# A change to a kernel

A Trainium2 kernel in raw Bass. Each change is traced through the code before it is run; then its result is given, and at the end why.

## The inputs

From the reference program:

~~~python
kernel_name = 'mk_gnn_resnorm_d1_gnn_r8_23a17b'
~~~

The reference program's inputs, by name, type and shape:

~~~text
x: float32 [12500, 160]
src: int32 [400000]
dst: int32 [400000]
edge_attr_4: float32 [400000, 4]
edge_attr_64: float32 [400000, 64]
node_vec1: float32 [12500, 1]
L0_gnn_lin1_ws: float32 [64, 64]
L0_gnn_lin1_wv: float32 [32, 32]
L0_gnn_fc_w1: float32 [64, 64]
L0_gnn_fc_w2: float32 [64, 224]
L0_gnn_sc_ws: float32 [64, 96]
L0_gnn_sc_wv: float32 [32, 32]
L0_gnn_lin2_ws: float32 [96, 96]
L0_gnn_lin2_wv: float32 [128, 32]
~~~

## The kernel

This version passes the check below. Parts that the changes do not touch are left out, as marked.

~~~python
from contextlib import ExitStack
import numpy as np
import concourse.bass as bass
from concourse import mybir
F32 = mybir.dt.float32
I32 = mybir.dt.int32
ALU = mybir.AluOpType
ACT = mybir.ActivationFunctionType
AX = mybir.AxisListType
ds = bass.ds
P = 128
N, E = 12500, 400000
S, V, HID = 64, 32, 64
F = S + 3 * V
SO = S + V
WN = 2 * S + 3 * V
PW = 2 * S + 9 * V
K4 = 4
AW = F
TW = AW - P
EPS = 1e-5
TILES = E // P
GT = 5
GROUPS = TILES // GT
PAIRS = GROUPS // 2
W = 32
GE = GT * P
CH = GE // 2
# ... lines 29 to 37 stand in the diff
    [(P_W3, 5, 1, 0)],
    [(P_W2, 2, 1, 0), (P_W5 + 32, 3, 1, 64)],
# ... lines 40 to 48 left out
    start, blocks, step, _ = piece
# ... lines 50 to 53 left out
def setup_block(nc, io, m):
    with ExitStack() as ctx:
        def sb(name, shape, dt=F32):
            return ctx.enter_context(nc.sbuf_tensor(name, shape, dt))
        def sem(name):
            return ctx.enter_context(nc.semaphore(name))
        xs = sb("xs", [S, 2, CB * P])
        xv = sb("xv", [3 * V, 2, CB * P])
# ... lines 62 to 67 left out
        ones = sb("ones", [P, P])
# ... lines 69 to 76 left out
        stage_s1 = sb("stage_s1", [P, SO])
        stage_w4 = sb("stage_w4", [P, SO])
# ... lines 79 to 86 stand in the diff
        psa = ctx.enter_context(nc.psum_tensor("psa", [P, 512], F32))
        psf = ctx.enter_context(nc.psum_tensor("psf", [P, 512], F32))
# ... lines 89 to 91 left out
        s_iota = sem("iotas_made")
# ... lines 93 to 101 left out
        s_badn = sem("misses_counted")
# ... lines 103 to 107 left out
        chunks = NBLK // CB
        rest = N - chunks * CB * P
        block = ctx.enter_context(nc.Block())
        n_w = 0
        @block.sync
        def _(sp):
# ... lines 114 to 150 left out
            with sp.Fori(1, chunks // 2) as i:
                for c in range(2):
                    sp.wait_ge(s_hps, CB * (2 * i + c - 1))
                    sp.sem_inc(s_tick, 1)
                    load_x(c, (2 * i + c) * (CB * P), CB * P)
            sp.wait_ge(s_hps, CB * (chunks - 1))
            load_x(0, chunks * CB * P, rest)
            for c in range(2):
                sp.wait_ge(s_hout[c], 16 * (chunks // 2 + (2 if c == 0 else 0)))
            sp.wait_ge(s_edge, 48)
        @block.gpsimd
        def _(pool):
# ... lines 163 to 168 stand in the diff
            step = [0]
            def then(ins):
                ins.then_inc(s_dve, 1)
                step[0] += 1
# ... lines 173 to 185 stand in the diff
            for k in range(K4):
                for b in range(K4):
                    r = slice(W * b, W * b + W)
                    if b == k:
                        last = nc.vector.tensor_copy(m.shift[r, k, :], iot4[r, k, :])
# ... lines 191 to 231 left out
            then(nc.vector.tensor_tensor(local, m.dst[:].rearrange("p (g t) -> p g t", t=GT),
                                         baseb[:].unsqueeze(2).to_broadcast([P, GROUPS, GT]), ALU.subtract))
# ... lines 234 to 240 stand in the diff
            nc.vector.tensor_scalar(bad[:, 3:4], ext[:, 3:4], 0.0, None, ALU.is_lt)
# ... lines 242 to 248 stand in the diff
        def _(pe):
            pe.wait_ge(s_id, 1)
            pe.wait_ge(s_node, 32)
            nc.tensor.transpose(psa[:, 0:NBLK], arow[:], m.ident[0:NBLK, 0:NBLK]).then_inc(s_at, 1)
# ... lines 253 to 271 left out
            nc.tensor.matmul(psb[:, 0, 0:half], ones[0:1, :], basef[:, 0:half], start=True, stop=True)
            nc.tensor.matmul(psb[:, 1, 0:GROUPS - half], ones[0:1, :], basef[:, half:GROUPS],
# ... lines 274 to 280 stand in the diff
            def chunk(c, i, first):
                if not first:
                    act.wait_ge(s_hout[c], 16 * i)
                for b in range(CB):
                    if b % 2 == 0:
                        act.wait_ge(s_hps, CB * (2 * i + c) + b + 2)
                        act.sem_inc(s_tick, 1)
                    nc.scalar.activation(hrow[:, c, b, :], psh[c][:, b // 2, F * (b % 2):F * (b % 2) + F], ACT.Copy,
                                         scale=m.a[:, ds((2 * i + c) * CB + b, 1)]).then_inc(s_hcp, 1)
                act.wait_ge(s_hcp, CB * (2 * i + c + 1))
                act.dma_start(m.h[ds((2 * i + c) * (CB * P), CB * P), :].rearrange("(b p) f -> p b f", p=P),
                              hrow[:, c, :, :]).then_inc(s_hout[c], 16)
            for c in range(2):
                chunk(c, 0, True)
            with act.Fori(1, chunks // 2) as i:
                for c in range(2):
                    chunk(c, i, False)
            act.wait_ge(s_hout[0], 16 * (chunks // 2))
            done = CB * chunks
            for b, width in enumerate([P, LASTN]):
                act.wait_ge(s_hps, done + 2)
                nc.scalar.activation(hrow[0:width, 0, b, :], psh[0][0:width, 0, F * b:F * b + F], ACT.Copy,
                                     scale=m.a[0:width, done + b:done + b + 1]).then_inc(s_hcp, 1)
# ... lines 304 to 310 stand in the diff
        def sem(name):
            return ctx.enter_context(nc.semaphore(name))
        es = sb("es", [P, 2, CH])
        hid = sb("hid", [P, 2 * CH])
        idx = sb("idx", [P, 2 * GT], I32)
        rows = sb("rows", [P, 2 * GT, F])
        prod = sb("prod", [P, 2 * GT, PW])
# ... lines 318 to 323 stand in the diff
        nbefore = sb("nbefore", [P, 2])
        rowf = sb("rowf", [P, 2])
# ... lines 326 to 334 stand in the diff
        w_ready = sem("w_ready")
        half_done = sem("half_done")
        idx_ready = sem("idx_ready")
        idx_seen = sem("idx_seen")
        loads_seen = sem("loads_seen")
        row_loaded = [sem(f"row_loaded{j}") for j in range(2 * GT)]
        hot_ready = sem("hot_ready")
        prod_ready = sem("prod_ready")
# ... lines 343 to 362 left out
        g_added = sem("g_added")
        block = ctx.enter_context(nc.Block())
        def weigh(out, w, row):
            w543 = w[:, S:S + 3 * V].rearrange("p (w c) -> p w c", w=3)
            nc_out = out[:, P_W5:P_W1].rearrange("p (w i c) -> p w i c", w=3, i=3)
            ev = row[:, S:F].rearrange("p (i c) -> p i c", i=3)
            return nc.vector.tensor_tensor(nc_out, w543.unsqueeze(2).to_broadcast([P, 3, 3, V]),
                                           ev.unsqueeze(1).to_broadcast([P, 3, 3, V]), ALU.mult)
# ... lines 371 to 375 left out
        def weigh_scalars(out, w, row, n):
            return nc.vector.tensor_tensor(two_runs(out, P_W2, P_W1, n), two_runs(w, 0, S + 3 * V, n),
# ... lines 378 to 384 stand in the diff
                    sp.sem_inc(loads_seen, 1)
                for g in range(halves):
                    sp.dma_start(es[S * g:S * g + S, c, :],
                                 io["esT"][:, ds(i * (2 * GE) + g * GE + c * CH, CH)]).then_inc(es_loaded[c], 16)
            def store(g, i, first=False):
                at = sp.value_load(m.base[0:1, ds(2 * i + g, 1)], min_val=0, max_val=N - 1)
                sp.wait_ge(agg_copied, 2 * i + g + 1)
                sp.sem_inc(loads_seen, 1)
# ... lines 393 to 396 left out
                sp.sem_inc(loads_seen, 1)
                window = m.agg[ds(at, W), :]
                sp.dma_start(window[:, 0:K4 * P].rearrange("n (k c) -> k n c", k=K4),
# ... lines 400 to 405 stand in the diff
                for c in range(2):
                    load(c, 1, 2, True)
                for c in range(2):
# ... lines 409 to 419 stand in the diff
                    store(0, i)
                    store(1, i)
# ... lines 422 to 427 stand in the diff
                    sp.dma_start(m.agg[ds(b * P, P), :], gsum[:]).then_inc(g_cleared, 16)
                sp.wait_ge(g_cleared, 16 * (AGG_ROWS // P))
                def tile(t, first):
                    if not first:
                        sp.wait_ge(g_added, 16 * t)
                        sp.sem_inc(loads_seen, 1)
                    sp.dma_start(es[0:S, 0, 0:P], io["esT"][:, ds(t * P, P)]).then_inc(g_es, 16)
                    sp.dma_start(dstrow[:], io["dst"][ds(t, 1), :].to_broadcast([P, P])).then_inc(g_dst, 16)
# ... lines 436 to 444 stand in the diff
                        pool.wait_ge(idx_ready, 2 * i + j // GT + 1)
                        pool.sem_inc(idx_seen, 1)
                    nc.gpsimd.indirect_dma_start(
                        out=rows[:, j, :], out_offset=None, in_=m.h,
                        in_offset=bass.IndirectOffsetOnAxis(ap=idx[:, j:j + 1], axis=0)).then_inc(row_loaded[j], 16)
            with pool.If(miss == 0):
                with pool.Fori(0, PAIRS) as i:
                    gather(i, 2 * GT)
                gather(PAIRS, GT)
            with pool.Else():
                with pool.Fori(0, TILES) as t:
                    pool.wait_ge(g_idx, t + 1)
                    pool.sem_inc(g_seen, 1)
                    nc.gpsimd.indirect_dma_start(
                        out=rows[:, 0, :], out_offset=None, in_=m.h,
                        in_offset=bass.IndirectOffsetOnAxis(ap=idx[:, 0:1], axis=0)).then_inc(g_rows, 16)
                    pool.wait_ge(g_copy, t + 1)
                    pool.sem_inc(g_seen, 1)
                    nc.gpsimd.indirect_dma_start(
                        out=m.agg, out_offset=bass.IndirectOffsetOnAxis(ap=row[:, 0:1], axis=0),
# ... lines 465 to 471 stand in the diff
                    act.wait_ge(w_ready, free)
                r = slice(0, S * halves)
                nc.scalar.activation(hid[r, CH * c:CH * c + CH], psh[r, 0:CH], ACT.Silu,
                                     scale=HID ** -0.5).then_inc(hid_ready, 1)
            def copy_out(g, i, free):
                act.wait_ge(group_summed, 2 * i + g + 1)
# ... lines 478 to 483 stand in the diff
                for c in range(2):
# ... lines 485 to 501 stand in the diff
                    nc.scalar.activation(hid[0:S, 0:P], psh[0:S, 0:P], ACT.Silu,
                                         scale=HID ** -0.5).then_inc(g_act, 1)
                    act.wait_ge(g_sum, t + 1)
                    for h, bank in enumerate(psg):
                        sums = bank[:, 0:2 * AW].rearrange("p (k c) -> p k c", k=2)
                        whole = gsum[:, 2 * P * h:2 * P * h + 2 * P].rearrange("p (k c) -> p k c", k=2)
                        apart = gsum[:, K4 * P + 2 * TW * h:K4 * P + 2 * TW * h + 2 * TW].rearrange("p (k c) -> p k c", k=2)
# ... lines 509 to 517 stand in the diff
            def shift_matrix(g, i):
                return nc.vector.tensor_tensor(
# ... lines 520 to 522 left out
            def products(i, first, tiles, following):
                if not first:
                    dve.wait_ge(prod_ready, DUOS * i)
# ... lines 526 to 529 left out
                for d in range((tiles + 1) // 2):
# ... lines 531 to 537 left out
                    if not first:
                        dve.wait_ge(duo_summed, DUOS * (i - 1) + d + 1)
# ... lines 540 to 543 left out
                    nc.vector.tensor_tensor(
                        sel[:, t, :, :], hot[:, t, :].unsqueeze(2).to_broadcast([P, n, K4, W]),
                        m.e4[:, ds(i * (2 * GT) + 2 * d, n), :].unsqueeze(3).to_broadcast([P, n, K4, W]), ALU.mult)
                    dve.wait_ge(w_ready, DUOS * i + d + 1)
# ... lines 548 to 567 stand in the diff
                with dve.Fori(0, TILES) as t:
                    step = [0]
                    def then(ins):
                        ins.then_inc(g_step, 1)
                        step[0] += 1
                        dve.wait_ge(g_step, t * STEPS + step[0])
# ... lines 574 to 585 left out
                        nc.vector.tensor_tensor(gsel[:, k, :], same[:], m.e4[:, ds(t, 1), k].to_broadcast([P, P]), ALU.mult)
                    dve.wait_ge(g_w, t + 1)
# ... lines 588 to 596 stand in the diff
                    pe.wait_ge(hid_ready, 2 * i + c)
# ... lines 598 to 605 stand in the diff
                    r = slice(S * (j // GT), S * (j // GT) + S)
                    col = P * (j % GT)
# ... lines 608 to 614 stand in the diff
                last_tile = min(2 * d + 2, tiles) - 1
                for j in range(2 * d, last_tile + 1):
# ... lines 617 to 627 left out
                    if j % GT == GT - 1:
# ... lines 629 to 635 left out
                        ins.then_inc(group_summed, 1)
            def iteration(i, first, second, following):
                for d in range(DUOS):
                    weights(d, i, 2 * GT, first)
                    if d in (1, 4) and following:
                        hidden(d // 4, i + 1, following, True)
                    if d >= 2:
# ... lines 643 to 654 stand in the diff
                sums(3, PAIRS - 1, 2 * GT, False)
                weights(1, PAIRS, GT, False)
                sums(4, PAIRS - 1, 2 * GT, False)
# ... lines 658 to 663 stand in the diff
                    nc.tensor.matmul(psh[:, 0:P], m.fc1[0:S, :], es[0:S, 0, 0:P], start=True, stop=True).then_inc(g_hid, 1)
                    pe.wait_ge(g_act, t + 1)
                    nc.tensor.matmul(psw[0][:, 0, :], hid[0:S, 0:P], m.fc2[0:S, :], start=True, stop=True).then_inc(g_w, 1)
                    pe.wait_ge(g_prod, t + 1)
                    for k in range(K4):
                        for piece in PICK[k]:
                            at = AW * (k % 2) + piece[3]
                            ins = nc.tensor.matmul(psg[k // 2][:, at:at + 32 * piece[1]], gsel[:, k, :],
# ... lines 672 to 905 stand in the diff
            return ctx.enter_context(nc.sbuf_tensor(name, shape, dt))
        m = Shared()
        m.h = nc.dram_tensor("h_table", (N, F), F32).ap()
        m.agg = nc.dram_tensor("agg_table", (AGG_ROWS, K4 * AW), F32).ap()
        m.src = sb("src_cols", [P, TILES], I32)
        m.dst = sb("dst_cols", [P, TILES], I32)
        m.local = sb("dst_in_window", [P, TILES])
        m.e4 = sb("e4_cols", [P, TILES, K4])
        m.base = sb("window_base", [1, GROUPS], I32)
        m.delta = sb("window_step", [P, GROUPS])
# ... lines 916 to 921 stand in the diff
        m.shift = sb("shift", [P, K4, W])
        m.spare = sb("spare", [P, 1], I32)
        m.fc1 = sb("fc1", [P, P])
        m.fc2 = sb("fc2", [P, WN])
        m.mscs = sb("mscs", [S, SO])
        m.mscv = sb("mscv", [3 * V, 3 * V])
        m.m0 = sb("m0", [P, 2 * SO])
        m.m4 = sb("m4", [P, SO])
# ... lines 930 to 937 stand in the diff
    from concourse.bass_utils import run_bass_kernel_spmd
    x, src, dst = np.asarray(x), np.asarray(src), np.asarray(dst)
    e4, es = np.asarray(edge_attr_4), np.asarray(edge_attr_64)
    xT = np.concatenate([x[:, :S].T, x[:, S:].reshape(N, V, 3).transpose(2, 1, 0).reshape(3 * V, N)])
# ... lines 942 to 950 left out
    io, launch = {}, {}
# ... lines 952 to 954 left out
        io[name] = nc.dram_tensor(f"in_{name}", a.shape, mybir.dt.from_np(a.dtype), kind="ExternalInput").ap()
# ... lines 956 to 958 left out
~~~

## The check

Each version is built for the chip and then run in the instruction-level simulator with its race detector on. The run must end, and the outputs must be finite and agree with the reference within bounds. A version can fail by a data race, a semaphore race, a deadlock, NaN or inf, wrong values, a read of memory that it has not written, or a refusal by the build. The simulator fills memory that was never written with NaN and refuses most reads of bytes that still belong to an earlier tile. The race detector takes semaphore waits and drains, with what follows from them, as order. Queue order serves between TensorE's matmuls and transposes, except in the row-tile case below; on another engine it does not order a compute instruction's write after an earlier compute instruction's read, whatever the distance. It also counts as data races, when nothing orders them, two engines on one PSUM bank and 32-partition quadrant, reads included; two matmuls from different row tiles of one tiling mode into one bank and quadrant; and two Pool instructions in which different Q7 cores both read or both write the same 16 partitions, the cores being counted from each operand's start partition. A wait on an engine's compute instruction covers its earlier compute instructions. Most reads of SBUF or PSUM bytes last written under another tensor's name are refused, padding included.

## Change 1, to the kernel above

~~~diff
--- before.py
+++ after.py
@@ -29,9 +29,12 @@
 DUOS = 5
 NBLK = (N + P - 1) // P
 LASTN = N - (NBLK - 1) * P
+LEAD = 25
+CYCLES = (PAIRS - 1 - LEAD) // 3
 CB = 4
 AGG_ROWS = 99 * P
 SPARE = N + W
+BANK = [0, 1, 2, 0, 1]
 P_W2, P_W5, P_W4, P_W3, P_W1 = 0, 64, 160, 256, 352
 W_ORDER = [(64, 64), (192, 32), (160, 32), (128, 32), (0, 64)]
 PICK = [
@@ -79,8 +82,10 @@
         basef = sb("basef", [1, GROUPS])
         baseb = sb("baseb", [P, GROUPS])
         delta = sb("delta", [P, GROUPS])
-        ext = sb("ext", [P, 4])
-        bad = sb("bad", [P, 6])
+        ext = sb("ext", [P, 5])
+        bad = sb("bad", [P, 7])
+        ends = sb("ends", [P, CYCLES], I32)
+        past = sb("past_ends", [P, CYCLES])
         badn = sb("badn", [1, 1])
         psh = [ctx.enter_context(nc.psum_tensor(f"psh{i}", [P, 2, 512], F32)) for i in range(2)]
         psb = ctx.enter_context(nc.psum_tensor("psb", [P, 2, 512], F32))
@@ -163,6 +168,7 @@
             nc.gpsimd.iota(iot[:], pattern=[[1, P]], base=0, channel_multiplier=-1).then_inc(s_iota, 1)
             nc.gpsimd.iota(iot4[:], pattern=[[-W, K4], [-1, W]], base=0, channel_multiplier=1).then_inc(s_iota, 1)
             nc.gpsimd.iota(iotw[:], pattern=[[1, W]], base=0, channel_multiplier=0).then_inc(s_iota, 1)
+            nc.gpsimd.iota(ends[:], pattern=[[P, CYCLES]], base=P, channel_multiplier=0).then_inc(s_iota, 1)
             nc.gpsimd.iota(m.spare[:], pattern=[[1, 1]], base=SPARE, channel_multiplier=1).then_inc(s_iota, 1)
         @block.vector
         def _(dve):
@@ -173,13 +179,14 @@
                 dve.wait_ge(s_dve, step[0])
             then(nc.vector.memset(m.fc1[:], 0.0))
             nc.vector.memset(arow[:], 0.0).then_inc(s_zero, 1)
-            dve.wait_ge(s_iota, 4)
+            dve.wait_ge(s_iota, 5)
             then(nc.vector.tensor_copy(iotf[:], iot[:]))
             then(nc.vector.tensor_scalar(m.ident[:], iotf[:], 0.0, None, ALU.is_equal))
             nc.vector.tensor_scalar(m.earlier[:], iotf[:], 0.0, None, ALU.is_lt).then_inc(s_id, 1)
             nc.vector.tensor_copy(m.win[:], iotw[:])
             nc.vector.memset(m.mv[:], 0.0)
             nc.vector.memset(m.m0[:], 0.0)
+            nc.vector.memset(m.eps[:], EPS)
             nc.vector.memset(m.mscv[:], 0.0)
             nc.vector.memset(lw1v[:], 0.0)
             then(nc.vector.memset(ones[:], 1.0))
@@ -234,7 +241,11 @@
             nc.vector.tensor_reduce(ext[:, 0:1], m.local[:], AX.X, ALU.max)
             nc.vector.tensor_reduce(ext[:, 1:2], m.local[:], AX.X, ALU.min)
             nc.vector.tensor_reduce(ext[:, 2:3], m.delta[:], AX.X, ALU.max)
-            then(nc.vector.tensor_reduce(ext[:, 3:4], m.delta[:], AX.X, ALU.min))
+            nc.vector.tensor_reduce(ext[:, 3:4], m.delta[:], AX.X, ALU.min)
+            final = 2 * (LEAD - 1)
+            then(nc.vector.tensor_tensor(past[:], baseb[:, final:final + 6 * (CYCLES - 1) + 1:6], ends[:], ALU.subtract))
+            then(nc.vector.tensor_reduce(ext[:, 4:5], past[:], AX.X, ALU.min))
+            nc.vector.tensor_scalar(bad[:, 6:7], ext[:, 4:5], 0.0, None, ALU.is_lt)
             nc.vector.tensor_scalar(bad[:, 0:1], ext[:, 0:1], float(W - 1), None, ALU.is_gt)
             nc.vector.tensor_scalar(bad[:, 1:2], ext[:, 1:2], 0.0, None, ALU.is_lt)
             nc.vector.tensor_scalar(bad[:, 2:3], ext[:, 2:3], float(W), None, ALU.is_gt)
@@ -242,7 +253,7 @@
             nc.vector.tensor_scalar(bad[:, 4:5], baseb[:, 0:1], 0.0, None, ALU.is_gt)
             nc.vector.tensor_scalar(bad[:, 5:6], baseb[:, GROUPS - 1:GROUPS], float(N - W), None, ALU.is_lt).then_inc(s_bad, 1)
             dve.wait_ge(s_badn, 1)
-            then(nc.vector.tensor_reduce(badn[:], psf[0:1, 0:6], AX.X, ALU.add))
+            then(nc.vector.tensor_reduce(badn[:], psf[0:1, 0:7], AX.X, ALU.add))
             then(nc.vector.tensor_copy(m.misses[:], badn[:]))
             nc.vector.memset(m.aggsb[:], 0.0)
         @block.tensor
@@ -274,7 +285,7 @@
                              start=True, stop=True).then_inc(s_bb, 1)
             chunk(0, chunks // 2, [P, LASTN], True)
             pe.wait_ge(s_bad, 1)
-            nc.tensor.matmul(psf[0:1, 0:6], ones[:, 0:1], bad[:], start=True, stop=True).then_inc(s_badn, 1)
+            nc.tensor.matmul(psf[0:1, 0:7], ones[:, 0:1], bad[:], start=True, stop=True).then_inc(s_badn, 1)
         @block.scalar
         def _(act):
             act.wait_ge(s_a, 1)
@@ -304,7 +315,7 @@
             act.wait_ge(s_hcp, done + 2)
             act.dma_start(m.h[done * P:done * P + P, :], hrow[:, 0, 0, :]).then_inc(s_hout[0], 16)
             act.dma_start(m.h[done * P + P:N, :], hrow[0:LASTN, 0, 1, :]).then_inc(s_hout[0], 16)
-def edge_block(nc, io, m):
+def main_block(nc, io, m):
     with ExitStack() as ctx:
         def sb(name, shape, dt=F32):
             return ctx.enter_context(nc.sbuf_tensor(name, shape, dt))
@@ -318,6 +329,19 @@
         hot = sb("hot", [P, 2 * GT, W])
         sel = sb("sel", [P, 2 * GT, K4, W])
         carry = sb("carry", [P, 2, K4, W])
+        xs = sb("xs_block", [S, P])
+        xv = sb("xv_block", [3 * V, P])
+        xr = sb("x_block", [P, F])
+        ag = sb("agg_block", [P, K4 * AW])
+        turned = sb("turned", [P, K4 + 1, P])
+        act_s = sb("act_s", [P, S])
+        tanh_g = sb("tanh_g", [P, V])
+        gate = sb("gate", [P, V])
+        stats = sb("stats", [P, 6])
+        moments = sb("moments", [P, 2])
+        std = sb("std", [P, 2])
+        y = sb("y", [P, F])
+        normed = sb("normed", [P, F])
         dstrow = sb("dstrow", [P, P], I32)
         same = sb("same", [P, P])
         before = sb("before", [P, P])
@@ -326,9 +350,22 @@
         row = sb("row", [P, 1], I32)
         gsel = sb("gsel", [P, K4, P])
         gsum = sb("gsum", [P, K4 * AW])
-        psw = [ctx.enter_context(nc.psum_tensor(f"psw{d}", [P, 2, WN], F32)) for d in range(DUOS)]
+        psw = [ctx.enter_context(nc.psum_tensor(f"psw{d}", [P, 2, WN], F32)) for d in range(3)]
         psh = ctx.enter_context(nc.psum_tensor("psx", [P, 512], F32))
         psg = [ctx.enter_context(nc.psum_tensor(f"psg{g}", [P, 512], F32)) for g in range(2)]
+        pst = [ctx.enter_context(nc.psum_tensor(f"pst{s}", [P, 512], F32)) for s in range(2)]
+        n_in = sem("n_in")
+        n_turned = sem("n_turned")
+        n_copied = sem("n_copied")
+        n_lin = sem("n_lin")
+        n_act = sem("n_act")
+        n_step = sem("n_step")
+        n_mixed = sem("n_mixed")
+        n_std = sem("n_std")
+        n_rstd = sem("n_rstd")
+        n_norm = sem("n_norm")
+        n_out = sem("n_out")
+        n_tick = sem("n_tick")
         es_loaded = [sem(f"es_loaded{c}") for c in range(2)]
         hid_summed = sem("hid_summed")
         hid_ready = sem("hid_ready")
@@ -378,7 +415,7 @@
                                            row[:, :, 0:S].unsqueeze(2).to_broadcast([P, n, 2, S]), ALU.mult)
         @block.sync
         def _(sp):
-            miss = sp.value_load(m.misses[0:1, 0:1], min_val=0, max_val=6 * P)
+            miss = sp.value_load(m.misses[0:1, 0:1], min_val=0, max_val=7 * P)
             def load(c, i, halves, free):
                 if free:
                     sp.wait_ge(hid_summed, 2 * (i - 1) + c + 1)
@@ -400,6 +437,19 @@
                              m.aggsb[:, g, 0:P]).then_inc(agg_stored[g], 16)
                 sp.dma_start(window[:, K4 * P:K4 * AW].rearrange("n (k c) -> k n c", k=K4),
                              m.aggsb[:, g, P:AW]).then_inc(agg_stored[g], 16)
+            def node_load(j, first=False, width=P):
+                if not first:
+                    sp.wait_ge(n_mixed, j)
+                    sp.sem_inc(loads_seen, 1)
+                r = ds(j * P, width)
+                sp.dma_start(ag[0:width, :], m.agg[r, :]).then_inc(n_in, 16)
+                sp.dma_start(xr[0:width, :], io["x"][r, :]).then_inc(n_in, 16)
+                sp.dma_start(xs[:, 0:width], io["xT"][0:S, r]).then_inc(n_in, 16)
+                sp.dma_start(xv[:, 0:width], io["xT"][S:F, r]).then_inc(n_in, 16)
+            def node_store(j, width=P):
+                sp.wait_ge(n_norm, j + 1)
+                sp.sem_inc(loads_seen, 1)
+                sp.dma_start(io["out"][ds(j * P, width), :], normed[0:width, :]).then_inc(n_out, 16)
             with sp.If(miss == 0):
                 for c in range(2):
                     load(c, 0, 2, False)
@@ -409,11 +459,25 @@
                     load(c, 2, 2, True)
                 store(0, 0, True)
                 store(1, 0)
-                with sp.Fori(2, PAIRS - 1) as i:
+                def pair(i):
                     for c in range(2):
                         load(c, i + 1, 2, True)
                     store(0, i - 1)
                     store(1, i - 1)
+                def cycle(j, first):
+                    pair(j * 3 + LEAD)
+                    node_load(j, first)
+                    pair(j * 3 + LEAD + 1)
+                    pair(j * 3 + LEAD + 2)
+                    if not first:
+                        node_store(j - 1)
+                with sp.Fori(2, LEAD) as i:
+                    pair(i)
+                cycle(0, True)
+                with sp.Fori(1, CYCLES) as j:
+                    cycle(j, False)
+                for i in range(LEAD + 3 * CYCLES, PAIRS - 1):
+                    pair(i)
                 for c in range(2):
                     load(c, PAIRS, 1, True)
                 for i in range(PAIRS - 2, PAIRS):
@@ -422,6 +486,9 @@
                 store(0, PAIRS)
                 sp.wait_ge(agg_stored[0], 32 * (PAIRS + 1))
                 sp.wait_ge(agg_stored[1], 32 * PAIRS)
+                for j in range(CYCLES, NBLK):
+                    node_load(j, width=P if j < NBLK - 1 else LASTN)
+                    node_store(j - 1)
             with sp.Else():
                 sp.wait_ge(g_zero, 1)
                 with sp.Fori(0, AGG_ROWS // P) as b:
@@ -436,9 +503,18 @@
                 tile(0, True)
                 with sp.Fori(1, TILES) as t:
                     tile(t, False)
+                sp.wait_ge(g_added, 16 * TILES)
+                node_load(0, True)
+                with sp.Fori(1, NBLK - 1) as j:
+                    node_load(j)
+                    node_store(j - 1)
+                node_load(NBLK - 1, width=LASTN)
+                node_store(NBLK - 2)
+            node_store(NBLK - 1, LASTN)
+            sp.wait_ge(n_out, 16 * NBLK)
         @block.gpsimd
         def _(pool):
-            miss = pool.value_load(m.misses[0:1, 0:1], min_val=0, max_val=6 * P)
+            miss = pool.value_load(m.misses[0:1, 0:1], min_val=0, max_val=7 * P)
             def gather(i, tiles):
                 for j in range(tiles):
                     if j % GT == 0:
@@ -465,7 +541,7 @@
                         in_=gsum[:], in_offset=None, compute_op=ALU.add).then_inc(g_added, 16)
         @block.scalar
         def _(act):
-            miss = act.value_load(m.misses[0:1, 0:1], min_val=0, max_val=6 * P)
+            miss = act.value_load(m.misses[0:1, 0:1], min_val=0, max_val=7 * P)
             def activate(c, i, halves, free):
                 act.wait_ge(hid_summed, 2 * i + c + 1)
                 if free is not None:
@@ -478,6 +554,21 @@
                 if free:
                     act.wait_ge(agg_stored[g], 32 * i)
                 nc.scalar.activation(m.aggsb[:, g, :], psg[g][:, 0:AW], ACT.Copy).then_inc(agg_copied, 1)
+            def node_copy(j, width=P):
+                act.wait_ge(n_turned, j + 1)
+                whole = pst[0][:].rearrange("p (q n) -> p q n", q=K4)[:, :, 0:width]
+                nc.scalar.activation(turned[:, 0:K4, 0:width], whole, ACT.Copy)
+                nc.scalar.activation(turned[:, K4, 0:width], pst[1][:, 0:width], ACT.Copy).then_inc(n_copied, 1)
+            def node_gates(j, width=P):
+                act.wait_ge(n_lin, j + 1)
+                act.sem_inc(n_tick, 1)
+                r = slice(0, width)
+                nc.scalar.activation(act_s[r, :], pst[1][r, 0:S], ACT.Silu, scale=m.a[r, ds(j, 1)])
+                nc.scalar.activation(tanh_g[r, :], pst[1][r, S:SO], ACT.Tanh, scale=m.ahalf[r, ds(j, 1)]).then_inc(n_act, 1)
+            def node_std(j, width=P):
+                act.wait_ge(n_mixed, j + 1)
+                r = slice(0, width)
+                nc.scalar.activation(std[r, 0:1], moments[r, 1:2], ACT.Sqrt, bias=m.eps[r, :]).then_inc(n_std, 1)
             with act.If(miss == 0):
                 for c in range(2):
                     activate(c, 0, 2, None)
@@ -485,17 +576,39 @@
                     activate(c, 1, 2, DUOS - 1 + c)
                 copy_out(0, 0, False)
                 copy_out(1, 0, False)
-                with act.Fori(1, PAIRS - 1) as i:
+                def pair(i):
                     for c in range(2):
                         activate(c, i + 1, 2, DUOS * i + DUOS - 1 + c)
                     copy_out(0, i, True)
                     copy_out(1, i, True)
+                def cycle(j, first):
+                    if not first:
+                        node_gates(j - 1)
+                    pair(j * 3 + LEAD)
+                    if not first:
+                        node_std(j - 1)
+                    pair(j * 3 + LEAD + 1)
+                    node_copy(j)
+                    pair(j * 3 + LEAD + 2)
+                with act.Fori(1, LEAD) as i:
+                    pair(i)
+                cycle(0, True)
+                with act.Fori(1, CYCLES) as j:
+                    cycle(j, False)
+                node_gates(CYCLES - 1)
+                node_std(CYCLES - 1)
+                for i in range(LEAD + 3 * CYCLES, PAIRS - 1):
+                    pair(i)
                 last = PAIRS - 1
                 for c in range(2):
                     activate(c, PAIRS, 1, DUOS * last + DUOS - 1 + c)
                 copy_out(0, last, True)
                 copy_out(1, last, True)
                 copy_out(0, PAIRS, True)
+                for j in range(CYCLES, NBLK - 1):
+                    node_copy(j)
+                    node_gates(j)
+                    node_std(j)
             with act.Else():
                 with act.Fori(0, TILES) as t:
                     act.wait_ge(g_hid, t + 1)
@@ -509,9 +622,16 @@
                         nc.scalar.activation(whole, sums[:, :, 0:P], ACT.Copy)
                         ins = nc.scalar.activation(apart, sums[:, :, P:AW], ACT.Copy)
                     ins.then_inc(g_copy, 1)
+                with act.Fori(0, NBLK - 1) as j:
+                    node_copy(j)
+                    node_gates(j)
+                    node_std(j)
+            node_copy(NBLK - 1, LASTN)
+            node_gates(NBLK - 1, LASTN)
+            node_std(NBLK - 1, LASTN)
         @block.vector
         def _(dve):
-            miss = dve.value_load(m.misses[0:1, 0:1], min_val=0, max_val=6 * P)
+            miss = dve.value_load(m.misses[0:1, 0:1], min_val=0, max_val=7 * P)
             def indices(half, i):
                 return nc.vector.tensor_copy(idx[:, GT * half:GT * half + GT],
                                              m.src[:, ds(i * (2 * GT) + GT * half, GT)])
@@ -548,20 +668,69 @@
                     for j in range(2 * d, 2 * d + n):
                         dve.wait_ge(row_loaded[j], 16 * (i + 1))
                     for j in range(2 * d, 2 * d + n):
-                        weigh(prod[:, j, :], psw[d][:, j % 2, :], rows[:, j, :])
-                    weigh_scalars(prod[:, t, :], psw[d][:, 0:n, :], rows[:, t, :], n).then_inc(prod_ready, 1)
+                        weigh(prod[:, j, :], psw[BANK[d]][:, j % 2, :], rows[:, j, :])
+                    weigh_scalars(prod[:, t, :], psw[BANK[d]][:, 0:n, :], rows[:, t, :], n).then_inc(prod_ready, 1)
                     if d == 2 and following:
                         indices(0, i + 1).then_inc(idx_ready, 1)
                     if d == 4 and following > GT:
                         indices(1, i + 1).then_inc(idx_ready, 1)
+            MIX_STEPS = 5
+            def node_mix(j, first=False, width=P):
+                r = slice(0, width)
+                step = [0]
+                def then(ins):
+                    ins.then_inc(n_step, 1)
+                    step[0] += 1
+                    dve.wait_ge(n_step, j * MIX_STEPS + step[0])
+                dve.wait_ge(n_act, j + 1)
+                if not first:
+                    dve.wait_ge(n_norm, j)
+                nc.vector.tensor_tensor(y[r, 0:S], act_s[r, :], xr[r, 0:S], ALU.add)
+                then(nc.vector.tensor_scalar(gate[r, :], tanh_g[r, :], 0.5, 0.5, ALU.mult, ALU.add))
+                then(nc.vector.scalar_tensor_tensor(
+                    y[r, S:F].rearrange("p (d i) -> p d i", i=3), pst[1][r, SO:2 * SO].rearrange("p (d i) -> p d i", i=3),
+                    m.a[r, ds(j, 1)], gate[r, :].unsqueeze(2).to_broadcast([width, V, 3]), ALU.mult, ALU.mult))
+                then(nc.vector.tensor_tensor(y[r, S:F], y[r, S:F], xr[r, S:F], ALU.add))
+                then(nc.vector.bn_stats(stats[r, :], y[r, :]))
+                dve.sem_inc(n_tick, 1)
+                then(nc.vector.bn_aggr(moments[r, :], stats[r, :]))
+                dve.sem_inc(n_mixed, 1)
+            def node_norm(j, first=False, width=P):
+                r = slice(0, width)
+                dve.wait_ge(n_std, j + 1)
+                if not first:
+                    dve.wait_ge(n_out, 16 * j)
+                nc.vector.reciprocal(std[r, 1:2], std[r, 0:1]).then_inc(n_rstd, 1)
+                dve.wait_ge(n_rstd, j + 1)
+                nc.vector.tensor_scalar(normed[r, :], y[r, :], moments[r, 0:1], std[r, 1:2],
+                                        ALU.subtract, ALU.mult).then_inc(n_norm, 1)
             with dve.If(miss == 0):
                 indices(0, 0).then_inc(idx_ready, 1)
                 indices(1, 0).then_inc(idx_ready, 1)
                 products(0, True, 2 * GT, 2 * GT)
-                with dve.Fori(1, PAIRS - 1) as i:
+                def cycle(j, first, second=False):
+                    products(j * 3 + LEAD, False, 2 * GT, 2 * GT)
+                    if not first:
+                        node_mix(j - 1, first=second)
+                    products(j * 3 + LEAD + 1, False, 2 * GT, 2 * GT)
+                    if not first:
+                        node_norm(j - 1, first=second)
+                    products(j * 3 + LEAD + 2, False, 2 * GT, 2 * GT)
+                with dve.Fori(1, LEAD) as i:
                     products(i, False, 2 * GT, 2 * GT)
+                cycle(0, True)
+                cycle(1, False, True)
+                with dve.Fori(2, CYCLES) as j:
+                    cycle(j, False)
+                for i in range(LEAD + 3 * CYCLES, PAIRS - 1):
+                    products(i, False, 2 * GT, 2 * GT)
+                node_mix(CYCLES - 1)
+                node_norm(CYCLES - 1)
                 products(PAIRS - 1, False, 2 * GT, GT)
                 products(PAIRS, False, GT, 0)
+                for j in range(CYCLES, NBLK - 1):
+                    node_mix(j)
+                    node_norm(j)
             with dve.Else():
                 nc.vector.memset(gsum[:], 0.0).then_inc(g_zero, 1)
                 STEPS = 6
@@ -588,9 +757,16 @@
                     dve.wait_ge(g_rows, 16 * (t + 1))
                     weigh(prod[:, 0, :], psw[0][:, 0, :], rows[:, 0, :])
                     weigh_scalars(prod[:, 0:1, :], psw[0][:, 0:1, :], rows[:, 0:1, :], 1).then_inc(g_prod, 1)
+                node_mix(0, True)
+                node_norm(0, True)
+                with dve.Fori(1, NBLK - 1) as j:
+                    node_mix(j)
+                    node_norm(j)
+            node_mix(NBLK - 1, width=LASTN)
+            node_norm(NBLK - 1, width=LASTN)
         @block.tensor
         def _(pe):
-            miss = pe.value_load(m.misses[0:1, 0:1], min_val=0, max_val=6 * P)
+            miss = pe.value_load(m.misses[0:1, 0:1], min_val=0, max_val=7 * P)
             def hidden(c, i, halves, free):
                 pe.wait_ge(es_loaded[c], 32 * i + 16 * halves)
                 if free:
@@ -598,8 +774,10 @@
                 r = slice(0, S * halves)
                 nc.tensor.matmul(psh[r, 0:CH], m.fc1[r, r], es[r, c, :], start=True, stop=True).then_inc(hid_summed, 1)
             def weights(d, i, tiles, first):
-                if not first:
-                    pe.wait_ge(prod_ready, DUOS * (i - 1) + d + 1)
+                if d > 2:
+                    pe.wait_ge(prod_ready, DUOS * i + d - 2)
+                elif not first:
+                    pe.wait_ge(prod_ready, DUOS * (i - 1) + (d + 4 if d < 2 else 3))
                 if d < 2:
                     pe.wait_ge(hid_ready, 2 * i + d + 1)
                 for j in range(2 * d, min(2 * d + 2, tiles)):
@@ -608,7 +786,7 @@
                     if j == GT:
                         last.then_inc(half_done, 1)
                         pe.wait_ge(half_done, i + 1)
-                    last = nc.tensor.matmul(psw[d][:, j % 2, :], hid[r, col:col + P], m.fc2[r, :], start=True, stop=True)
+                    last = nc.tensor.matmul(psw[BANK[d]][:, j % 2, :], hid[r, col:col + P], m.fc2[r, :], start=True, stop=True)
                 last.then_inc(w_ready, 1)
             def sums(d, i, tiles, first):
                 pe.wait_ge(prod_ready, DUOS * i + d + 1)
@@ -643,12 +821,39 @@
                         sums(d - 2, i, 2 * GT, first)
                     elif not first:
                         sums(d + 3, i - 1, 2 * GT, second)
+            def node_turn(j, width=P):
+                pe.wait_ge(n_in, 64 * (j + 1))
+                for q in range(K4 + 1):
+                    at = P * (q % K4)
+                    ins = nc.tensor.transpose(pst[q // K4][:, at:at + width], ag[0:width, P * q:P * q + P],
+                                              m.ident[0:width, 0:width])
+                ins.then_inc(n_turned, 1)
+            def node_lin(j, width=P):
+                pe.wait_ge(n_copied, j + 1)
+                both, outs, outv = (pst[1][0:width, a:b] for a, b in ((0, 2 * SO), (0, SO), (SO, 2 * SO)))
+                steps = [(both, turned[:, 0, 0:width], m.m0[:]), (outs, turned[:, K4, 0:width], m.m4[:]),
+                         (outs, xs[:, 0:width], m.mscs[:])]
+                steps += [(outv, turned[:, i + 1, 0:width], m.mv[:, i, :]) for i in range(3)]
+                steps += [(outv, xv[:, 0:width], m.mscv[:])]
+                for q, (out, left, right) in enumerate(steps):
+                    ins = nc.tensor.matmul(out, left, right, start=(q == 0), stop=(q == len(steps) - 1), skip_group_check=True)
+                ins.then_inc(n_lin, 1)
             with pe.If(miss == 0):
                 for c in range(2):
                     hidden(c, 0, 2, c > 0)
                 iteration(0, True, False, 2)
                 iteration(1, False, True, 2)
-                with pe.Fori(2, PAIRS - 1) as i:
+                def cycle(j):
+                    iteration(j * 3 + LEAD, False, False, 2)
+                    iteration(j * 3 + LEAD + 1, False, False, 2)
+                    node_turn(j)
+                    iteration(j * 3 + LEAD + 2, False, False, 2)
+                    node_lin(j)
+                with pe.Fori(2, LEAD) as i:
+                    iteration(i, False, False, 2)
+                with pe.Fori(0, CYCLES) as j:
+                    cycle(j)
+                for i in range(LEAD + 3 * CYCLES, PAIRS - 1):
                     iteration(i, False, False, 2)
                 iteration(PAIRS - 1, False, False, 1)
                 weights(0, PAIRS, GT, False)
@@ -658,6 +863,9 @@
                 weights(2, PAIRS, GT, False)
                 for d in range(3):
                     sums(d, PAIRS, GT, False)
+                for j in range(CYCLES, NBLK - 1):
+                    node_turn(j)
+                    node_lin(j)
             with pe.Else():
                 with pe.Fori(0, TILES) as t:
                     pe.wait_ge(g_es, 16 * (t + 1))
@@ -672,234 +880,11 @@
                                                    picked(prod[:, 0, :], piece), start=True, stop=True,
                                                    skip_group_check=True)
                     ins.then_inc(g_sum, 1)
-def node_block(nc, io, m):
-    with ExitStack() as ctx:
-        def sb(name, shape, dt=F32):
-            return ctx.enter_context(nc.sbuf_tensor(name, shape, dt))
-        def sem(name):
-            return ctx.enter_context(nc.semaphore(name))
-        xs = sb("nxs", [S, 2, CB * P])
-        xv = sb("nxv", [3 * V, 2, CB * P])
-        xr = sb("nxr", [P, 2, CB, F])
-        ag = sb("nag", [P, 2, CB, K4 * AW])
-        turned = sb("turned", [P, 2, K4 + 1, P])
-        act_s = sb("act_s", [P, 2, S])
-        tanh_g = sb("tanh_g", [P, 2, V])
-        gate = sb("gate", [P, 2, V])
-        stats = sb("stats", [P, 6])
-        aggr = sb("aggr", [P, 2])
-        y = sb("y", [P, NBLK, F])
-        moments = sb("moments", [P, NBLK, 2])
-        rstd = sb("rstd", [P, NBLK])
-        pst = [ctx.enter_context(nc.psum_tensor(f"pst{s}", [P, 2, 512], F32)) for s in range(2)]
-        pso = [ctx.enter_context(nc.psum_tensor(f"pso{s}", [P, 512], F32)) for s in range(2)]
-        n_in = [sem(f"n_in{c}") for c in range(2)]
-        n_turned = sem("n_turned")
-        n_copied_v = sem("n_copied_v")
-        n_copied_s = sem("n_copied_s")
-        n_lin = sem("n_lin")
-        n_act = sem("n_act")
-        n_tick = sem("n_tick")
-        n_step = sem("n_step")
-        n_y = sem("n_y")
-        n_clear = sem("n_clear")
-        n_var = sem("n_var")
-        n_std = sem("n_std")
-        n_norm = sem("n_norm")
-        n_out = sem("n_out")
-        chunks = NBLK // CB
-        ITER = 2 * CB
-        ITERS = chunks // 2
-        block = ctx.enter_context(nc.Block())
-        def blocks_of(i):
-            return [(i * ITER + q, q // CB, q % CB, P) for q in range(ITER)]
-        rest = [(ITERS * ITER, 0, 0, P), (ITERS * ITER + 1, 0, 1, LASTN)]
-        @block.sync
-        def _(sp):
-            def load(c, i):
-                at = (2 * i + c) * (CB * P)
-                for dst, src in ((ag, m.agg), (xr, io["x"])):
-                    sp.dma_start(dst[:, c, :, :], src[ds(at, CB * P), :].rearrange("(b p) f -> p b f", p=P)).then_inc(n_in[c], 16)
-                sp.dma_start(xs[:, c, :], io["xT"][0:S, ds(at, CB * P)]).then_inc(n_in[c], 16)
-                sp.dma_start(xv[:, c, :], io["xT"][S:F, ds(at, CB * P)]).then_inc(n_in[c], 16)
-            for c in range(2):
-                load(c, 0)
-            with sp.Fori(1, ITERS) as i:
-                for c in range(2):
-                    sp.wait_ge(n_y, CB * (2 * i + c - 1))
-                    sp.sem_inc(n_tick, 1)
-                    load(c, i)
-            sp.wait_ge(n_y, CB * (2 * ITERS - 1))
-            for n, _c, b, width in rest:
-                r = slice(n * P, n * P + width)
-                sp.dma_start(ag[0:width, 0, b, :], m.agg[r, :]).then_inc(n_in[0], 16)
-                sp.dma_start(xr[0:width, 0, b, :], io["x"][r, :]).then_inc(n_in[0], 16)
-                sp.dma_start(xs[:, 0, b * P:b * P + width], io["xT"][0:S, r]).then_inc(n_in[0], 16)
-                sp.dma_start(xv[:, 0, b * P:b * P + width], io["xT"][S:F, r]).then_inc(n_in[0], 16)
-            with sp.Fori(0, chunks) as i:
-                sp.wait_ge(n_norm, CB * (i + 1))
-                sp.sem_inc(n_tick, 1)
-                sp.dma_start(io["out"][ds(i * (CB * P), CB * P), :].rearrange("(b p) f -> p b f", p=P),
-                             y[:, ds(i * CB, CB), :]).then_inc(n_out, 16)
-            sp.wait_ge(n_norm, NBLK)
-            for n, _c, _b, width in rest:
-                sp.dma_start(io["out"][n * P:n * P + width, :], y[0:width, n, :]).then_inc(n_out, 16)
-            sp.wait_ge(n_out, 16 * (chunks + 2))
-        @block.tensor
-        def _(pe):
-            def turn(blk, free):
-                n, c, b, width = blk
-                s = b % 2
-                if free:
-                    pe.wait_ge(n_copied_v, n - 1)
-                    pe.wait_ge(n_copied_s, n - 1)
-                rows = ag[0:width, c, b, :]
-                eye = m.ident[0:width, 0:width]
-                for q in range(K4 + 1):
-                    at = P * (q % 3)
-                    ins = nc.tensor.transpose(pst[s][:, q // 3, at:at + width], rows[:, P * q:P * q + P], eye)
-                ins.then_inc(n_turned, 1)
-            def lin2(blk, free):
-                n, c, b, width = blk
-                s = b % 2
-                pe.wait_ge(n_copied_v, n + 1)
-                pe.wait_ge(n_copied_s, n + 1)
-                if free:
-                    pe.wait_ge(n_y, n - 1)
-                nodes = slice(b * P, b * P + width)
-                both, outs, outv = (pso[s][0:width, x:y] for x, y in ((0, 2 * SO), (0, SO), (SO, 2 * SO)))
-                steps = [(both, turned[:, s, 0, 0:width], m.m0[:]), (outs, turned[:, s, K4, 0:width], m.m4[:]),
-                         (outs, xs[:, c, nodes], m.mscs[:])]
-                steps += [(outv, turned[:, s, i + 1, 0:width], m.mv[:, i, :]) for i in range(3)]
-                steps += [(outv, xv[:, c, nodes], m.mscv[:])]
-                for q, (out, left, right) in enumerate(steps):
-                    ins = nc.tensor.matmul(out, left, right, start=(q == 0), stop=(q == len(steps) - 1), skip_group_check=True)
-                ins.then_inc(n_lin, 1)
-            def iteration(i, first):
-                todo = blocks_of(i)
-                for q, blk in enumerate(todo):
-                    if q == 0:
-                        pe.wait_ge(n_in[0], 64 * (i + 1))
-                    if q == CB:
-                        pe.wait_ge(n_in[1], 64 * (i + 1))
-                    turn(blk, not first or q >= 2)
-                    if q:
-                        lin2(todo[q - 1], not first or q >= 3)
-                    elif not first:
-                        lin2((i * ITER - 1, 1, CB - 1, P), True)
-            iteration(0, True)
-            with pe.Fori(1, ITERS) as i:
-                iteration(i, False)
-            pe.wait_ge(n_in[0], 64 * ITERS + 128)
-            turn(rest[0], True)
-            lin2((ITERS * ITER - 1, 1, CB - 1, P), True)
-            turn(rest[1], True)
-            lin2(rest[0], True)
-            lin2(rest[1], True)
-        @block.scalar
-        def _(act):
-            def copy(blk, free):
-                n, _c, b, width = blk
-                s = b % 2
-                act.wait_ge(n_turned, n + 1)
-                if free:
-                    act.wait_ge(n_lin, n - 1)
-                src = pst[s][:, 1, 0:2 * P].rearrange("p (i n) -> p i n", i=2)[:, :, 0:width]
-                nc.scalar.activation(turned[:, s, 3:5, 0:width], src, ACT.Copy).then_inc(n_copied_s, 1)
-            def gates(blk):
-                n, _c, b, width = blk
-                s = b % 2
-                act.wait_ge(n_lin, n + 1)
-                act.sem_inc(n_tick, 1)
-                col = ds(n, 1)
-                nc.scalar.activation(act_s[0:width, s, :], pso[s][0:width, 0:S], ACT.Silu, scale=m.a[0:width, col])
-                nc.scalar.activation(tanh_g[0:width, s, :], pso[s][0:width, S:SO], ACT.Tanh,
-                                     scale=m.ahalf[0:width, col]).then_inc(n_act, 1)
-            def iteration(i, first):
-                todo = blocks_of(i)
-                for q, blk in enumerate(todo):
-                    copy(blk, not first or q >= 2)
-                    if q:
-                        gates(todo[q - 1])
-                    elif not first:
-                        gates((i * ITER - 1, 1, CB - 1, P))
-            iteration(0, True)
-            with act.Fori(1, ITERS) as i:
-                iteration(i, False)
-            copy(rest[0], True)
-            gates((ITERS * ITER - 1, 1, CB - 1, P))
-            copy(rest[1], True)
-            gates(rest[0])
-            gates(rest[1])
-            act.wait_ge(n_var, 1)
-            nc.scalar.activation(rstd[:], rstd[:], ACT.Sqrt).then_inc(n_std, 1)
-        @block.vector
-        def _(dve):
-            nc.vector.memset(moments[:], 0.0).then_inc(n_clear, 1)
-            dve.wait_ge(n_clear, 1)
-            STEPS = 5
-            def copy(blk, free):
-                n, _c, b, width = blk
-                s = b % 2
-                dve.wait_ge(n_turned, n + 1)
-                if free:
-                    dve.wait_ge(n_lin, n - 1)
-                src = pst[s][:, 0, 0:3 * P].rearrange("p (i n) -> p i n", i=3)[:, :, 0:width]
-                nc.vector.tensor_copy(turned[:, s, 0:3, 0:width], src).then_inc(n_copied_v, 1)
-            def finish(blk):
-                n, c, b, width = blk
-                s = b % 2
-                r = slice(0, width)
-                step = [0]
-                def then(ins):
-                    ins.then_inc(n_step, 1)
-                    step[0] += 1
-                    dve.wait_ge(n_step, n * STEPS + step[0])
-                row = y[r, ds(n, 1), :].rearrange("p o f -> p (o f)")
-                vec = row[:, S:F].rearrange("p (d i) -> p d i", i=3)
-                dve.wait_ge(n_act, n + 1)
-                then(nc.vector.tensor_scalar(gate[r, s, :], tanh_g[r, s, :], 0.5, 0.5, ALU.mult, ALU.add))
-                nc.vector.tensor_tensor(row[:, 0:S], act_s[r, s, :], xr[r, c, b, 0:S], ALU.add)
-                then(nc.vector.scalar_tensor_tensor(
-                    vec, pso[s][r, SO:2 * SO].rearrange("p (d i) -> p d i", i=3), m.a[r, ds(n, 1)],
-                    gate[r, s, :].unsqueeze(2).to_broadcast([width, V, 3]), ALU.mult, ALU.mult))
-                then(nc.vector.tensor_tensor(row[:, S:F], row[:, S:F], xr[r, c, b, S:F], ALU.add))
-                dve.sem_inc(n_tick, 1)
-                then(nc.vector.bn_stats(stats[r, :], row))
-                dve.sem_inc(n_tick, 1)
-                then(nc.vector.bn_aggr(aggr[r, :], stats[r, :]))
-                dve.sem_inc(n_tick, 1)
-                nc.vector.tensor_copy(moments[r, ds(n, 1), :], aggr[r, :].unsqueeze(1)).then_inc(n_y, 1)
-            def iteration(i, first):
-                todo = blocks_of(i)
-                for q, blk in enumerate(todo):
-                    copy(blk, not first or q >= 2)
-                    if q:
-                        finish(todo[q - 1])
-                    elif not first:
-                        finish((i * ITER - 1, 1, CB - 1, P))
-            iteration(0, True)
-            with dve.Fori(1, ITERS) as i:
-                iteration(i, False)
-            copy(rest[0], True)
-            finish((ITERS * ITER - 1, 1, CB - 1, P))
-            copy(rest[1], True)
-            finish(rest[0])
-            finish(rest[1])
-            dve.wait_ge(n_y, NBLK)
-            nc.vector.tensor_scalar(rstd[:], moments[:, :, 1], EPS, None, ALU.add).then_inc(n_var, 1)
-            dve.wait_ge(n_std, 1)
-            nc.vector.reciprocal(rstd[:], rstd[:]).then_inc(n_var, 1)
-            dve.wait_ge(n_var, 2)
-            def normalize(n, width):
-                row = y[0:width, ds(n, 1), :].rearrange("p o f -> p (o f)")
-                nc.vector.tensor_scalar(row, row, moments[0:width, ds(n, 1), 0], rstd[0:width, ds(n, 1)],
-                                        ALU.subtract, ALU.mult).then_inc(n_norm, 1)
-            with dve.Fori(0, chunks) as i:
-                for b in range(CB):
-                    normalize(i * CB + b, P)
-            for n, _c, _b, width in rest:
-                normalize(n, width)
+                with pe.Fori(0, NBLK - 1) as j:
+                    node_turn(j)
+                    node_lin(j)
+            node_turn(NBLK - 1, LASTN)
+            node_lin(NBLK - 1, LASTN)
 def build(nc, io):
     with ExitStack() as ctx:
         def sb(name, shape, dt=F32):
@@ -916,6 +901,7 @@
         m.misses = sb("misses", [1, 1], I32)
         m.a = sb("a_cols", [P, NBLK])
         m.ahalf = sb("a_half", [P, NBLK])
+        m.eps = sb("eps", [P, 1])
         m.ident = sb("ident", [P, P])
         m.earlier = sb("earlier", [P, P])
         m.win = sb("win", [P, W])
@@ -930,8 +916,7 @@
         m.mv = sb("mv", [P, 3, 3 * V])
         m.aggsb = sb("aggsb", [P, 2, AW])
         setup_block(nc, io, m)
-        edge_block(nc, io, m)
-        node_block(nc, io, m)
+        main_block(nc, io, m)
 def kernel(x, src, dst, edge_attr_4, edge_attr_64, node_vec1, L0_gnn_lin1_ws, L0_gnn_lin1_wv, L0_gnn_fc_w1,
            L0_gnn_fc_w2, L0_gnn_sc_ws, L0_gnn_sc_wv, L0_gnn_lin2_ws, L0_gnn_lin2_wv):
     import concourse.bacc as bacc
~~~

### Trace

1. Hunks in order.
- Constants: LEAD=25, CYCLES, BANK.
- Setup: `ext` 5 wide, `bad` 7 wide, new `ends`/`past`, a fifth iota, `m.eps`, `psf[0:1, 0:7]`.
- Main block: node buffers xs to normed; `psw` 5→3, `pst` 2 added, twelve n_* semaphores; `miss` bound 7*P.
- SP: node_load/node_store, cycles and tail.
- ACT: node_copy, node_gates, node_std.
- DVE: `psw[BANK[d]]`, node_mix, node_norm.
- PE: new waits in weights, node_turn, node_lin.
- node_block removed; its work now runs in the edge loop.

2. Sizes. TILES=3125, GROUPS=625, PAIRS=312, NBLK=98, LASTN=84. CYCLES=286//3=95. Cycle 94 covers pairs 307 to 309; `range(310, 311)` leaves pair 310; 311 and the half pair 312 follow. SP, ACT, DVE and PE use the same split, with no gap or repeat.

3. Setup. `ends` is written by Pool before the spare iota, and DVE waits `s_iota, 5`, which matches five increments. The slice `baseb[:, 48:613:6]` has 95 elements, in range of 625. `ext[:, 3:4]` loses its own wait, but the two later `then` calls cover it. `bad` column 6 precedes the instruction that raises s_bad. Seven columns reach psf, and seven are reduced. `m.eps` is memset on all 128 partitions in the earlier block. This closes.

4. PSUM. Each `psw` is 2*224*4 = 1792 B, one bank. 3+1+2+2 = 8 banks, the whole of PSUM and no more. SBUF growth is about 8.6 KB, while node_block with its 62 KB `y` goes; not near the limit.

5. Is a psw bank rewritten before it is read? Bank 0 serves d=0 and d=3. weights(3,i) waits `DUOS * i + d - 2` = 5i+1, duo 0 of the same pair. weights(4,i) waits 5i+2. weights(0,i+1) waits 5i+4, duo 3; weights(1,i+1) waits 5i+5; weights(2,i+1) waits 5i+3. Each count is exactly the last reader of that bank. Row tiles: weights(3) uses hid partitions 64 to 127 in a bank written from 0 to 63, but the chain w_ready → DVE → prod_ready separates them. Inside d=2 the half_done wait remains.

6. Can those waits hang? weights(3,i) needs duo 0 of i, which needs rows gathered by Pool, and weights(0,i), sums(0,i-1) and sums(2,i-1), all earlier on PE. weights(1,i+1) needs duo 4 of i, which needs w_ready 5i+5 and sums(4,i-1), issued in iteration i at d=1. At i=0, d=3 waits 1, which duo 0 supplies. In the half pair only d=0..2 run. No cycle.

7. Does node_load(j) read agg rows not yet stored? It follows pair 3j+25, which stores pair 24+3j, groups 48+6j and 49+6j. store(g,i) waits `agg_copied, 2 * i + g + 1`; the ACT copy before it waited `agg_stored[g], 32 * i`, so groups up to 47+6j have fully landed, by the full counts. The setup test demands base[48+6j] >= 128(j+1), so the stores of these two groups, landed or not, write above rows 128j..128j+127, and later windows do too. For j=0: groups ≤47 landed, base[48] ≥ 128. For j=94: groups ≤611, base[612] ≥ 12160. Steps are at most 32, so windows leave no hole.

8. Does the data take this path? Were dst sorted and roughly even, with 32 edges per node, a base would be near 20 per group: 12240 against 12160 at j=94, and more slack earlier. If it fails, misses is nonzero and the Else path runs; so the condition is guarded, not assumed.

9. Can SP's new waits starve PE? node_load(j) waits n_mixed j, with i0=3j+25. mix(j-1) needs products(i0) and gates(j-1). Gates sits before ACT pair i0 and needs lin(j-1), already issued. products(i0) needs weights up to d=4 of iteration i0. Their hid halves come from ACT pair i0-1, and the es data for hidden(·,i0+1) from SP pair i0, before node_load. weights(4) precedes hidden(1,i0+1), so ACT's later activate is not needed first. copy_out(1,i0-1) needs sums(4,i0-1) at d=1 of iteration i0, after hidden(0,i0+1), whose load is also earlier. No cycle.

10. The other new waits. std(j-1) follows pair i0 and needs only mix(j-1). norm(j-1) follows products(i0+1); it needs std, and `n_out, 16 * (j-1)`, raised by the store at the end of SP cycle j-1. turn(j) needs the four DMAs of node_load(j). node_copy(j) is behind copy_out(1,i0+1), which needs iteration i0+2 at d=1; PE reaches that after turn(j) without needing the copy. lin(j) then finds n_copied. This closes.

11. Exit from the loop, the most suspicious point: ACT runs gates(94) and std(94) before pair 310, while DVE runs mix(94) after products(310). Iteration 310 needs activate(·,310), done in pair 309. Its hidden(1,311) at d=4 waits for activate(0,311), behind std(94), but weights(4,310) is issued before that hidden. So products(310), mix(94) and std(94) proceed, and ACT then frees PE. SP: load 95, store 94, load 96, store 95, load 97, store 96, store 97; each wait is met by the preceding mix or norm. n_out ends at 16*98.

12. Reuse of single buffers. ag, xs, xv and xr are reloaded only after n_mixed j; mix(j-1) waited n_act, which followed n_lin, which followed the transposes. turn(j) inherits that through n_in, so pst[1] has been read by both ACT and DVE. lin(j) overwrites pst[1] after n_copied, raised by the copy that reads it. DVE reads pst[1] only after n_act. No bank meeting. The n_in count is waited only at a full 64 per block, with no later loads running.

13. DVE hazards: five `then` calls match MIX_STEPS. y, gate, stats, moments and std[:, 1:2] are rewritten after `n_norm, j`; ACT's std[:, 0:1] follows n_mixed, which is later still. normed waits for n_out. n_mixed is a sequencer increment, but it follows the wait on bn_aggr's completion, so the PSUM page's warning about a trailing increment is met.

14. Values. The lin group starts with 192 columns, its only first matmul; the Trainium skill's PSUM page says first_mm clears the bits over the bank and later flags accumulate. `both` covers outs and outv. Sqrt of var+eps and then reciprocal equals the old arithmetic. For block 97 every slice is 84 wide, and transposes write columns 0:84, which the copies read. eps is a [P,1] fp32 bias, legal for an activation.

15. Weighing: no fault found. Riskiest new access is the early DRAM read of agg, closed by `act.wait_ge(agg_stored[g], 32 * i)` through agg_copied together with the `past` test. The omitted lines of sums and store leave some remaining risk. Forecast: the version passes.

Verdict before the run: it passes the check (chance of passing: 84 in 100).

### Result

The version passed the check.

## Why change 1 passed

A near version failed with a data race:

~~~text
RaceCondition: Single-core race (core 0)
WRITE(y) without proper synchronization with prior op READ(y) which is DVE instruction #8660, but this WRITE is only synchronized with DVE instructions through #8659.
Prior Instruction I-3003 : DVE TensorScalarPtr wait:S[n_rstd]>=96 out=[dt.float32@normed_set:[[160, 128], [1, 160]]] in=[dt.float32@y_set:[[160, 128], [1, 160]], dt.float32@moments_set:[[2, 128], [1, 1]], dt.float32@std_set+1:[[2, 128], [1, 1]]] op0=AluOpType.subtract reverse0=False op1=AluOpType.mult reverse1=False apply_transpose=False is_tensor_scalar_addr=False is_scalar_tensor_tensor=False is_tensor_tensor_scan=False negate_second_output=False  update:S[n_norm]++1
[cut]
~~~

From that version to this one:

~~~diff
--- before.py
+++ after.py
@@ -676,5 +676,5 @@
                         indices(1, i + 1).then_inc(idx_ready, 1)
             MIX_STEPS = 5
-            def node_mix(j, width=P):
+            def node_mix(j, first=False, width=P):
                 r = slice(0, width)
                 step = [0]
@@ -684,4 +684,6 @@
                     dve.wait_ge(n_step, j * MIX_STEPS + step[0])
                 dve.wait_ge(n_act, j + 1)
+                if not first:
+                    dve.wait_ge(n_norm, j)
                 nc.vector.tensor_tensor(y[r, 0:S], act_s[r, :], xr[r, 0:S], ALU.add)
                 then(nc.vector.tensor_scalar(gate[r, :], tanh_g[r, :], 0.5, 0.5, ALU.mult, ALU.add))
@@ -710,5 +712,5 @@
                     products(j * 3 + LEAD, False, 2 * GT, 2 * GT)
                     if not first:
-                        node_mix(j - 1)
+                        node_mix(j - 1, first=second)
                     products(j * 3 + LEAD + 1, False, 2 * GT, 2 * GT)
                     if not first:
@@ -756,10 +758,10 @@
                     weigh(prod[:, 0, :], psw[0][:, 0, :], rows[:, 0, :])
                     weigh_scalars(prod[:, 0:1, :], psw[0][:, 0:1, :], rows[:, 0:1, :], 1).then_inc(g_prod, 1)
-                node_mix(0)
+                node_mix(0, True)
                 node_norm(0, True)
                 with dve.Fori(1, NBLK - 1) as j:
                     node_mix(j)
                     node_norm(j)
-            node_mix(NBLK - 1, LASTN)
+            node_mix(NBLK - 1, width=LASTN)
             node_norm(NBLK - 1, width=LASTN)
         @block.tensor
~~~

The place most easily broken is the reuse of the single `y` buffer from one node block to the next. `node_norm` reads it in `nc.vector.tensor_scalar(normed[r, :], y[r, :], ...)`, and the next `node_mix` begins by writing `y[r, 0:S]`, also on the vector engine. By the check's rule, queue order there does not put a write after an earlier read, at any distance.

The line that holds it is `dve.wait_ge(n_norm, j)` in `node_mix(j)`. `node_norm(j-1)` raises n_norm to j when its instruction completes, so the read of `y` has ended before the write.

The near version lacked that wait. Its message names a write of `y` unordered with the read in a `TensorScalarPtr` that waits `S[n_rstd]>=96` and updates n_norm. Since `node_norm(j)` waits n_rstd at j+1, that is block 95. The unordered writer is then likely the first `tensor_tensor` of `node_mix(96)`; the message prints no writer. With the wait, `node_mix(96)` needs n_norm at 96, which block 95's normalisation supplies.

The early read of `m.agg` is the other risk. It is held by `act.wait_ge(agg_stored[g], 32 * i)`, through agg_copied, and the `past` test that sends an unsuitable input to the other path.

On a chip. No chip run of this version is shown, and a pass in the simulator leaves that open.

The trace in hindsight. The forecast was right. Step 13 decided it: y and its companions "are rewritten after `n_norm, j`", the wait the near version lacked. It named that wait in passing; step 15 ranked the agg read as riskiest.

Step 4's "SBUF growth is about 8.6 KB" holds: the printed buffers from xs to normed, per partition, come to 512+512+640+2560+2560+256+128+128+24+8+8+640+640 = 8616 bytes, before m.eps, ends and past. Its conclusion stands too, as node_block's `y` (98*160*4 = 62720 bytes) goes.

The pass settles, for this input, the doubts over the omitted lines of `sums` and `store` and over a hang. Step 8's slack rested on a guess about dst; the guard makes it immaterial.

To carry over. When per-block node arrays become one buffer reused every block, find for each vector-engine write a wait that covers the previous block's last read of those bytes, even when that read was on the same engine, where an explicit drain serves too.
